# A change to a kernel

A Trainium2 kernel in raw Bass. Each change is traced through the code before it is run; then its result is given, and at the end why.

## The inputs

The reference program's inputs, by name, type and shape:

~~~text
x: float32 [1, 2048, 256]
ctx_1024: float32 [1, 1601, 256]
mask_BxSxS2_ik0: int32 [1, 2048, 1601]
g_xattn: float32 [2]
g_ffn: float32 [2]
L0_xattn_wq: float32 [256, 256]
L0_xattn_bq: float32 [256]
L0_xattn_wk: float32 [256, 256]
L0_xattn_bk: float32 [256]
L0_xattn_wv: float32 [256, 256]
L0_xattn_bv: float32 [256]
L0_xattn_wo: float32 [256, 256]
L0_xattn_bo: float32 [256]
L0_ffn_w1s: float32 [256, 1024]
L0_ffn_w2s: float32 [256, 1024]
L0_ffn_w3s: float32 [1024, 256]
L0_ffn_W1: float32 [8, 256, 1024]
L0_ffn_W2: float32 [8, 256, 1024]
L0_ffn_W3: float32 [8, 1024, 256]
L0_ffn_Wg: float32 [256, 8]
L1_xattn_wq: float32 [256, 256]
L1_xattn_bq: float32 [256]
L1_xattn_wk: float32 [256, 256]
L1_xattn_bk: float32 [256]
L1_xattn_wv: float32 [256, 256]
L1_xattn_bv: float32 [256]
L1_xattn_wo: float32 [256, 256]
L1_xattn_bo: float32 [256]
L1_ffn_W_gate_router: float32 [256, 8]
L1_ffn_expert_bias: float32 [8]
L1_ffn_Wg: float32 [8, 256, 192]
L1_ffn_Wu: float32 [8, 256, 192]
L1_ffn_Wd: float32 [8, 192, 256]
L1_ffn_Wg_s: float32 [256, 192]
L1_ffn_Wu_s: float32 [256, 192]
L1_ffn_Wd_s: float32 [192, 256]
~~~

## The kernel

This version passes the check below. Parts that the changes do not touch are left out, as marked.

~~~python
from contextlib import ExitStack
import concourse.bass as bass
from concourse import mybir
F32 = mybir.dt.float32
BF16 = mybir.dt.bfloat16
I32 = mybir.dt.int32
ALU = mybir.AluOpType
ACT = mybir.ActivationFunctionType
AX = mybir.AxisListType
P = 128
T = 2048
D = 256
S = 1601
H = 16
DK = D // H
DB = D // P
QT = T // P
KT = -(-S // P)
CH = 512
NC = T // CH
HALF = 1024
PART = 3
ROWS = 6 * DK
AUG = ROWS + PART
PIECES = [(0, 401), (401, 400), (801, 400), (1201, 400)]
VW = 32
NEG = -float(2 ** 100)
WINDOW = CH
E = 8
RING = 3
assert sum(n for _, n in PIECES) == S
def keys_of(kt):
    return min(P, S - kt * P)
def wait(eng, sem, value, apart=False):
# ... lines 35 to 41 left out
class Scope:
    used = []
    def __init__(self, nc, ctx, stage):
        self.nc, self.ctx, self.stage = nc, ctx, stage
    def sb(self, name, shape, dt):
        return self.ctx.enter_context(self.nc.sbuf_tensor(f"{self.stage}_{name}", shape, dt))
    def ps(self, name, shape, dt):
        return self.ctx.enter_context(self.nc.psum_tensor(f"{self.stage}_{name}", shape, dt))
    def sem(self, name):
        made = self.ctx.enter_context(self.nc.semaphore(f"{self.stage}_{name}"))
        Scope.used.append(made.num)
        return made
def clear_semaphores(nc):
# ... lines 55 to 62 left out
    with nc.Block() as block:
        @block.gpsimd
        def _(pool):
            for first, end in runs:
                pool.sem_clear(range(first, end))
def make_constants(nc, io, const):
    with ExitStack() as ctx:
        sc = Scope(nc, ctx, "const")
        filled, made, gates_in, gated = sc.sem("filled"), sc.sem("made"), sc.sem("gates_in"), sc.sem("gated")
        raw = sc.sb("raw_gates", [P, 4], F32)
        block = ctx.enter_context(nc.Block())
        @block.gpsimd
        def _(pool):
            pool.memset(const["ident"][:, :], 0.0).then_inc(filled, 1)
            pool.memset(const["ident_bf"][:, :], 0.0).then_inc(filled, 1)
            for n, m in enumerate((const["ident"], const["ident_bf"])):
                pool.wait_ge(filled, n + 1)
# ... lines 80 to 90 stand in the diff
        def _(sp):
            for n, g in enumerate(("g_xattn", "g_ffn")):
                sp.dma_start(raw[:, 2 * n:2 * n + 2],
                             io[g].rearrange("(a n) -> a n", a=1).broadcast_to([P, 2])).then_inc(gates_in, 16)
        @block.scalar
# ... lines 96 to 108 stand in the diff
        c_t = sc.sb("c_t", [P, DB, S], F32)
        wk_t = sc.sb("wk_t", [P, 2, DB, D], F32)
        wv_t = sc.sb("wv_t", [P, DB, 2, D], F32)
        bv = sc.sb("bv", [P, 2, D], F32)
# ... lines 113 to 164 stand in the diff
                    for eb in range(DB):
# ... lines 166 to 244 stand in the diff
    dve.tensor_tensor(rest, full, parts[0], ALU.subtract).then_inc(split, 1)
    dve.wait_ge(split, base + 2)
    dve.tensor_copy(parts[1], rest).then_inc(split, 1)
    dve.wait_ge(split, base + 3)
    dve.tensor_tensor(rest, rest, parts[1], ALU.subtract).then_inc(split, 1)
    dve.wait_ge(split, base + 4)
    dve.tensor_copy(parts[2], rest).then_inc(split, 1)
class Keys:
    def __init__(self, first, size, pieces, late, maxima_at):
        self.first, self.S, self.pieces = first, size, pieces
        self.KT = -(-size // P)
# ... lines 256 to 258 left out
        self.sums_at = min(late + 2, self.KT - 1)
        assert sum(n for _, n in pieces) == size and self.KT % RING == 1
    def keys_of(self, kt):
# ... lines 262 to 329 stand in the diff
        KT = keys.KT
        FIRST = min(8, KT)
        turn = [sc.ps(f"turn{n}", [P, 2 * FIRST * P], BF16) for n in range(2)]
        cut, turned, copied = sc.sem("cut"), sc.sem("turned"), sc.sem("copied")
        block = ctx.enter_context(nc.Block())
        kl = keys.keys_of(KT - 1)
# ... lines 336 to 338 left out
        def _(dve):
            if not whole:
                for t in range(QT):
                    dve.tensor_copy(mask_q[:, t], mask_all[:, t, keys.slice(0, keys.S)]).then_inc(cut, 1)
        @block.tensor
        def _(pe):
            for t in range(QT):
                if not whole:
                    pe.wait_ge(cut, t + 1)
                if t >= 2:
                    pe.wait_ge(copied, len(runs) * (t - 1))
                for kt in range(KT):
                    kn = keys.keys_of(kt)
                    last = pe.transpose(turn[t % 2][0:kn, kt * P:(kt + 1) * P], mask_q[:, t, kt * P:kt * P + kn],
                                        const["ident_bf"][:, :])
                last.then_inc(turned, 1)
        @block.scalar
        def _(act):
            for t in range(QT):
                act.wait_ge(turned, t + 1)
                src = turn[t % 2][:, :].rearrange("p (k q) -> p k q", q=P)
                for p, a, b in runs:
                    act.activation(mask_k[0:p, a:b, t * P:(t + 1) * P], src[0:p, a:b], ACT.Copy).then_inc(copied, 1)
def normalise(nc, const, stage, src, x_nt, x_n):
    with ExitStack() as ctx:
        sc = Scope(nc, ctx, stage)
        LD = 4
# ... lines 366 to 371 left out
        bank = [sc.ps(f"bank{n}", [P, CH], F32) for n in range(4)]
        landed = [sc.sem(f"landed{n}") for n in range(LD)]
        counted, spread, stable, rooted, inverted = (sc.sem(n) for n in ("counted", "spread", "stable", "rooted", "inverted"))
        scaled, turned = sc.sem("scaled"), sc.sem("turned")
        copied = [sc.sem("copied_dve"), sc.sem("copied_act")]
        block = ctx.enter_context(nc.Block())
        x_tiles = src.rearrange("(t p) d -> p t d", p=P)
        per = QT // LD
        @block.sync
        def _(sp):
            for n in range(LD):
                sp.dma_start(x_in[:, n * per:(n + 1) * per], x_tiles[:, n * per:(n + 1) * per]).then_inc(landed[n], 16)
# ... lines 384 to 407 left out
        def _(act):
            act.wait_ge(stable, 1)
            act.activation(std[:, :], var[:, :], ACT.Sqrt).then_inc(rooted, 1)
            for n in range(1, QT // 2, 2):
                copy_out(n, lambda o, i: act.activation(o, i, ACT.Copy), act)
        @block.tensor
        def _(pe):
            for n in range(QT // 2):
                if n >= 4:
                    pe.wait_ge(copied[n % 2], (n - 4) // 2 + 1)
                for t in (2 * n, 2 * n + 1):
                    pe.wait_ge(scaled, t + 1)
                    for b in range(DB):
# ... lines 421 to 437 stand in the diff
                if n >= 4:
                    pe.wait_ge(added, n - 3)
                for db in range(DB):
# ... lines 441 to 463 stand in the diff
    tail_rows = S - (KT - 1) * P
    with ExitStack() as ctx:
        sc = Scope(nc, ctx, f"attend{l}_{KT}")
        k_st = sc.sb("k_st", [AUG, RING, S], BF16)
        q_st = sc.sb("q_st", [AUG, RING, T], BF16)
# ... lines 469 to 472 left out
        junk = sc.sb("junk", [P, RING, PIECES[0][1]], BF16)
        m_rest = sc.sb("m_rest", [QT, P], F32)
        m_part = sc.sb("m_part", [QT, RING, PART, P], BF16)
        o_sb = sc.sb("o_sb", [P, CH], F32)
        inv_sum = sc.sb("inv_sum", [P, RING, NC, NC], F32)
        s_bank = [sc.ps(f"s_bank{n}", [P, HALF], F32) for n in range(2)]
        p_bank = [sc.ps(f"p_bank{n}", [P, CH], F32) for n in range(RING)]
# ... lines 480 to 485 stand in the diff
        entry_ready = sc.sem("entry_ready")
        entry_done = sc.sem("entry_done")
        max_ready = sc.sem("max_ready")
# ... lines 489 to 495 left out
        block = ctx.enter_context(nc.Block())
        LOADS = 9
# ... lines 498 to 540 left out
        def _(sp):
            def load(h, slot):
                ch = bass.ds(h * DK, DK)
                for g, n in GROUPS_K:
                    sp.dma_start(k_st[g * DK:(g + n) * DK, slot], scratch["k"][l, 0:n, ch, keys.slice(0, S)]).then_inc(stack_in[slot], 16)
                for g, n in GROUPS_Q:
                    sp.dma_start(q_st[g * DK:(g + 1) * DK, slot], scratch["q"][n, ch, :]).then_inc(stack_in[slot], 16)
            load(0, 0)
            for kt in range(KT):
                if kt == KT - 1 and tail_rows < P:
# ... lines 551 to 556 stand in the diff
                    prev = (slot - 1) % RING
                    for n in range(PART):
                        sp.dma_start(q_st[ROWS + n:ROWS + n + 1, prev].rearrange("a (t q) -> a t q", q=P),
# ... lines 560 to 566 left out
            for i in range(4):
                body(i, i % RING, True, i >= 2, i >= 1)
            with sp.Fori(4, H - RING, RING) as j:
                for u in range(RING):
# ... lines 571 to 576 stand in the diff
                pool.memset(values[:, KT - 1], 0.0).then_inc(tail_zero, 1)
                pool.wait_ge(tail_zero, 1)
            pool.memset(k_st[ROWS:AUG, :, :], 1.0).then_inc(fixed, 1)
# ... lines 580 to 590 left out
        def _(pe):
            pe.wait_ge(fixed, 3)
            def entry(i, slot, what, n):
                wait(pe, entry_done, entries_before(i) + (n - RING + 1))
                bank = bank_of(i, n)
# ... lines 596 to 603 left out
                else:
                    t, c = divmod(what, NP)
                    k0, kn = PIECES[c]
# ... lines 607 to 609 left out
            def scores(h, hs, kt, half):
                kn = keys_of(kt)
# ... lines 612 to 679 left out
        def _(dve):
# ... lines 681 to 691 left out
            def split_max(i, prev, n):
                wait(dve, entry_ready, entries_before(i) + (n + 1))
                turned = bank_of(i, n)[0:QT, 0:P]
# ... lines 695 to 703 left out
            def norm(i, slot, n):
# ... lines 705 to 709 left out
                dve.tensor_tensor(out, sums[:, :, :, 0:DK], inv_sum[:, slot].unsqueeze(3).to_broadcast([P, NC, NC, DK]),
                                  ALU.mult).then_inc(entry_done, 1)
            def body(i, slot, mx, tail, fresh):
# ... lines 713 to 721 left out
                if mx:
                    wait(dve, entry_done, entries_before(i) + many)
                    dve.tensor_reduce(row_max[:, slot, :], piece_max[:, slot], AX.X, ALU.max).then_inc(max_ready, 1)
            iterations(dve, body)
# ... lines 726 to 756 stand in the diff
        x_in = sc.sb("x_in", [P, QT, D], F32)
        a_t = sc.sb("a_t", [P, DB, T], F32)
        biased = sc.sb("biased", [P, 2, D], F32)
# ... lines 760 to 763 left out
        landed, marked, turned = sc.sem("landed"), sc.sem("marked"), sc.sem("turned")
        copied = sc.sem("copied")
        ready, with_bias, added, stored = sc.sem("ready"), sc.sem("with_bias"), sc.sem("added"), sc.sem("stored")
        block = ctx.enter_context(nc.Block())
        last_head = (H - 1) % RING
        @block.sync
        def _(sp):
            sp.dma_start(x_in[:, :, :], x_src.rearrange("(t p) d -> p t d", p=P)).then_inc(landed, 16)
            for n in range(4):
                sp.wait_ge(added, 4 * (n + 1))
                sp.dma_start(x_dst.rearrange("(t p) d -> p t d", p=P)[:, 4 * n:4 * n + 4],
                             x_out[:, 4 * n:4 * n + 4]).then_inc(stored, 16)
            sp.wait_ge(stored, 64)
# ... lines 777 to 799 left out
        def _(act):
            for n in range(QT // 2):
                act.wait_ge(turned, n + 1)
                act.activation(a_t[:, :, 2 * n * P:2 * (n + 1) * P].rearrange("p b (t q) -> p t b q", t=2),
                               t_bank[n % 4][:, :].rearrange("p (t b q) -> p t b q", t=2, b=DB), ACT.Copy)\
                    .then_inc(copied, 1)
# ... lines 806 to 839 left out
def route_and_share(nc, io, const, scratch, m, x_nt, x_n, acc, place, weight, slot_expert, resident=None):
    l, F, FW, FT, NS, K = m.l, m.F, m.FW, m.FT, m.NS, m.K
    with ExitStack() as ctx:
        sc = Scope(nc, ctx, f"share{l}")
# ... lines 844 to 846 left out
        bias = sc.sb("bias", [P, E], F32)
# ... lines 848 to 854 left out
        total = sc.sb("total", [P, QT, E], F32)
        count = sc.sb("count", [P, E], F32)
        over = sc.sb("over", [P, E, QT], F32)
        slots = sc.sb("slots", [P, E], F32)
        ends = sc.sb("ends", [P, 2, E], F32)
        start = sc.sb("start", [P, E], F32)
        row = sc.sb("row", [P, QT, E], F32)
# ... lines 862 to 872 left out
        router_in, w_in = sc.sem("router_in"), sc.sem("w_in")
# ... lines 874 to 880 left out
        block = ctx.enter_context(nc.Block())
        tiles = [(c, f) for c in range(NC) for f in range(FT)]
# ... lines 883 to 900 left out
        def _(pool):
            pool.wait_ge(placed, K)
            for k in range(K):
                for t in range(QT):
                    pool.indirect_dma_start(scratch["sorted"][l][:, :],
                                            bass.IndirectOffsetOnAxis(ap=place[:, k, t:t + 1], axis=0),
                                            x_n[:, t], None).then_inc(scattered, 16)
            pool.wait_ge(scattered, 16 * K * QT)
# ... lines 909 to 943 left out
        def _(act):
            act.wait_ge(logits_ready, 1)
            act.activation(scores[:, :, :], r_bank[:, :, :], ACT.Copy if l == 0 else ACT.Sigmoid).then_inc(logits_act, 1)
            for n, (c, f) in enumerate(tiles):
                act.wait_ge(gate_up[0], n + 1)
                if n >= 2:
                    act.wait_ge(hid_ready, n - 1)
                act.activation(g_act[:, n % 2], a_bank[n % 2][0:FW, :], m.func).then_inc(activated, 1)
# ... lines 952 to 1043 left out
        sc = Scope(nc, ctx, f"slots{l}")
        w_up = sc.sb("w_up", [P, 2, 2, DB, F], F32)
        w_dn = sc.sb("w_dn", [FW, 2, FT, D], F32)
        rows = sc.sb("rows", [P, 2, D], F32)
# ... lines 1048 to 1067 left out
        block = ctx.enter_context(nc.Block())
        assert NS % 2 == 1
        first = lambda s, n=1: isinstance(s, int) and s < n
# ... lines 1071 to 1249 left out
        sc = Scope(nc, ctx, f"slots{l}")
        rows = sc.sb("rows", [P, NS, D], F32)
# ... lines 1252 to 1263 left out
        block = ctx.enter_context(nc.Block())
# ... lines 1265 to 1279 left out
            tiles = scratch["sorted"][l].rearrange("(t p) d -> p t d", p=P)
# ... lines 1281 to 1390 left out
def collect(nc, const, scratch, m, acc, place, weight, x_src, x_dst):
    l, K = m.l, m.K
    with ExitStack() as ctx:
        sc = Scope(nc, ctx, f"collect{l}")
        back = sc.sb("back", [P, K, QT, D], F32)
        x_in = sc.sb("x_in", [P, QT, D], F32)
        x_landed, summed, final, stored = sc.sem("x_landed"), sc.sem("summed"), sc.sem("final"), sc.sem("stored")
        gathered = const["gathered"][l]
        block = ctx.enter_context(nc.Block())
        @block.gpsimd
        def _(pool):
            for t in range(QT):
                for k in range(K):
                    pool.indirect_dma_start(back[:, k, t], None, scratch["back"][l][:, :],
                                            bass.IndirectOffsetOnAxis(ap=place[:, k, t:t + 1], axis=0))\
                        .then_inc(gathered[t], 16)
            for t in range(QT):
                pool.wait_ge(gathered[t], 16 * K)
        @block.sync
        def _(sp):
            sp.dma_start(x_in[:, :, :], x_src.rearrange("(t p) d -> p t d", p=P)).then_inc(x_landed, 16)
            for n in range(4):
                sp.wait_ge(final, 4 * (n + 1))
                sp.dma_start(x_dst.rearrange("(t p) d -> p t d", p=P)[:, 4 * n:4 * n + 4],
                             acc[:, 4 * n:4 * n + 4]).then_inc(stored, 16)
            sp.wait_ge(stored, 64)
        @block.vector
        def _(dve):
            dve.wait_ge(x_landed, 16)
            for t in range(QT):
# ... lines 1421 to 1428 left out
                dve.scalar_tensor_tensor(out=acc[:, t], in0=acc[:, t], scalar=const["gates"][:, 2 + l:3 + l],
                                         in1=x_in[:, t], op0=ALU.mult, op1=ALU.add).then_inc(final, 1)
def flamingo_kernel(nc, io, out):
    Scope.used.clear()
    scratch = {
        "k": nc.dram_tensor("k_parts", [2, PART, D, S], BF16, kind="Internal").ap(),
        "q": nc.dram_tensor("q_parts", [PART, D, T], BF16, kind="Internal").ap(),
        "v": nc.dram_tensor("v_rows", [2, S, D], F32, kind="Internal").ap(),
        "sorted": [nc.dram_tensor(f"sorted{l}", [Moe(l).NS * P, D], F32, kind="Internal").ap() for l in range(2)],
        "back": [nc.dram_tensor(f"back{l}", [Moe(l).NS * P, D], F32, kind="Internal").ap() for l in range(2)],
    }
    x_mid = [nc.dram_tensor(f"x_mid{n}", [T, D], F32, kind="Internal").ap() for n in range(3)]
    x_of = [io["x"][0]] + x_mid + [out[0]]
    with ExitStack() as ctx:
        sc = Scope(nc, ctx, "keep")
# ... lines 1444 to 1450 stand in the diff
            "gates": sc.sb("gates", [P, 4], F32),
            "wq_t": sc.sb("wq_t", [P, 2, DB, D], F32), "wo_t": sc.sb("wo_t", [P, 2, DB, D], F32),
            "bqk": sc.sb("bqk", [P, 4 * DB], F32),
# ... lines 1454 to 1475 stand in the diff
            with ExitStack() as part:
                keep = Scope(nc, part, f"keep_f{l}")
                m = Moe(l)
                acc = keep.sb("acc", [P, QT, D], F32)
                place, weight = keep.sb("place", [P, m.K, QT], I32), keep.sb("weight", [P, m.K, QT], F32)
# ... lines 1481 to 1485 left out
                with ExitStack() as rows:
                    keep_x = Scope(nc, rows, f"keep_x{l}")
                    x_nt, x_n = keep_x.sb("x_nt", [P, DB, T], F32), keep_x.sb("x_n", [P, QT, D], F32)
# ... lines 1489 to 1500 left out
def kernel(**inputs):
# ... lines 1502 to 1506 left out
    arrays, io = {}, {}
# ... lines 1508 to 1510 left out
        io[name] = nc.dram_tensor(f"in_{name}_dram", a.shape, _mybir.dt.from_np(a.dtype), kind="ExternalInput").ap()
    (shape, dtype), = _OUTS
# ... lines 1513 to 1516 left out
~~~

## The check

Each version is built for the chip and then run in the instruction-level simulator with its race detector on. The run must end, and the outputs must be finite and agree with the reference within bounds. A version can fail by a data race, a semaphore race, a deadlock, NaN or inf, wrong values, a read of memory that it has not written, or a refusal by the build. The simulator fills memory that was never written with NaN and refuses most reads of bytes that still belong to an earlier tile.

## Change 1, to the kernel above

~~~diff
--- before.py
+++ after.py
@@ -80,11 +80,12 @@
                 pool.affine_select(out=m[:, :], in_=m[:, :], compare_op=ALU.not_equal, fill=1.0, base=0,
                                    pattern=[[-1, P]], channel_multiplier=1).then_inc(made, 1)
             pool.memset(const["ones"][:, :], 1.0).then_inc(filled, 1)
+            pool.memset(const["zeros"][:, :], 0.0).then_inc(made, 1)
             pool.memset(const["earlier"][:, :], 1.0).then_inc(filled, 1)
             pool.wait_ge(filled, 4)
             pool.affine_select(out=const["earlier"][:, :], in_=const["earlier"][:, :], compare_op=ALU.is_gt, fill=0.0,
                                base=0, pattern=[[1, P]], channel_multiplier=-1).then_inc(made, 1)
-            pool.wait_ge(made, 3)
+            pool.wait_ge(made, 4)
             for n in range(const["number"].shape[1]):
                 pool.memset(const["number"][:, n:n + 1], float(n)).then_inc(made, 1)
         @block.sync
@@ -96,13 +97,12 @@
         def _(act):
             act.wait_ge(gates_in, 32)
             act.activation(const["gates"][:, :], raw[:, :], ACT.Tanh).then_inc(gated, 1)
-def prepare_context(nc, io, const, scratch):
+def prepare_context(nc, io, const, scratch, mask_q, unseen):
     with ExitStack() as ctx:
         sc = Scope(nc, ctx, "ctx")
-        names = [f"L{l}_xattn_w{w}" for l in range(2) for w in "qkvo"]
-        NW = len(names)
-        ZR = 4
-        zeros = sc.sb("zeros", [P, ZR, D], F32)
+        order = "vkqo"
+        names = [f"L{l}_xattn_w{w}" for w in order for l in range(2)]
+        NW, LOADS, VR = len(names), 4, 4
         w_nat = sc.sb("w_nat", [P, NW, DB, D], F32)
         b_nat = sc.sb("b_nat", [2 * DB * 2, P], F32)
         c_nat = sc.sb("c_nat", [P, KT, D], F32)
@@ -113,52 +113,67 @@
         k_full = sc.sb("k_full", [P, DB, S], F32)
         k_rest = sc.sb("k_rest", [P, DB, S], F32)
         k_part = sc.sb("k_part", [P, PART, DB, S], BF16)
-        v_out = sc.sb("v_out", [P, KT, 2, D], F32)
-        bank = [sc.ps(f"bank{n}", [P, CH], F32) for n in range(8)]
-        w_in, b_in, c_in, bv_in = sc.sem("w_in"), sc.sem("b_in"), sc.sem("c_in"), sc.sem("bv_in")
+        v_out = sc.sb("v_out", [P, VR, 2, D], F32)
+        raw = sc.sb("raw", [P, 2, S], I32)
+        tile_sum = sc.sb("tile_sum", [P, S], BF16)
+        ones = sc.sb("ones", [P, 1], BF16)
+        bank = [sc.ps(f"bank{n}", [P, CH], F32) for n in range(4)]
+        w_in = [sc.sem(f"w_in_{w}") for w in order]
+        b_in, bv_in = sc.sem("b_in"), sc.sem("bv_in")
+        c_in = [sc.sem(f"c_in{n}") for n in range(LOADS)]
         turned, copied = sc.sem("turned"), sc.sem("copied")
+        b_turned, b_copied = sc.sem("b_turned"), sc.sem("b_copied")
         c_turned, c_copied = sc.sem("c_turned"), sc.sem("c_copied")
         k_ready, k_copied = sc.sem("k_ready"), sc.sem("k_copied")
         v_ready, v_added = sc.sem("v_ready"), sc.sem("v_added")
-        split, stored = sc.sem("split"), sc.sem("stored")
-        zeroed, cleared = sc.sem("zeroed"), sc.sem("cleared")
+        v_stored = [sc.sem(f"v_stored{n}") for n in range(VR)]
+        split = sc.sem("split")
+        k_stored = [sc.sem(f"k_stored{b}") for b in range(DB)]
+        landed = [sc.sem("landed0"), sc.sem("landed1")]
+        made, merged, one_made = sc.sem("made"), sc.sem("merged"), sc.sem("one_made")
         block = ctx.enter_context(nc.Block())
-        KCH = PIECES
+        units = [(l, b) for l in range(2) for b in range(DB)]
+        chunks = [(l, b, c) for l, b in units for c in range(len(PIECES))]
+        per = -(-(KT - 1) // LOADS)
         @block.gpsimd
         def _(pool):
-            pool.memset(zeros[:, :, :], 0.0).then_inc(zeroed, 1)
+            pool.memset(ones[:, :], 1.0).then_inc(one_made, 1)
+            pool.wait_ge(made, 1)
+            pool.tensor_copy(tile_sum[:, :], mask_q[:, 0]).then_inc(merged, 1)
+            for t in range(1, QT):
+                pool.wait_ge(made, t + 1)
+                pool.wait_ge(merged, t)
+                pool.tensor_tensor(tile_sum[:, :], tile_sum[:, :], mask_q[:, t], ALU.add).then_inc(merged, 1)
         @block.sync
         def _(sp):
+            def load_mask(t):
+                if t >= 2:
+                    sp.wait_ge(made, t - 1)
+                sp.dma_start(raw[:, t % 2], io["mask_BxSxS2_ik0"][0, t * P:(t + 1) * P, :]).then_inc(landed[t % 2], 16)
             for n, name in enumerate(names):
-                sp.dma_start(w_nat[:, n], io[name].rearrange("(b p) d -> p b d", p=P)).then_inc(w_in, 16)
-            for n, name in enumerate(["L0_xattn_bq", "L0_xattn_bk", "L1_xattn_bq", "L1_xattn_bk"]):
-                sp.dma_start(b_nat[DB * n:DB * n + DB, :], io[name].rearrange("(b p) -> b p", p=P)).then_inc(b_in, 16)
-            sp.wait_ge(zeroed, 1)
-            clears = 0
-            for rows in scratch["sorted"]:
-                tiles = rows.rearrange("(t p) d -> p t d", p=P)
-                for t in range(0, tiles.shape[1], ZR):
-                    n = min(ZR, tiles.shape[1] - t)
-                    sp.dma_start(tiles[:, t:t + n], zeros[:, 0:n]).then_inc(cleared, 16)
-                    clears += 1
-            for l in range(2):
+                sp.dma_start(w_nat[:, n], io[name].rearrange("(b p) d -> p b d", p=P)).then_inc(w_in[n // 2], 16)
+                if n == 3:
+                    load_mask(0)
+                    load_mask(1)
+            for kt in range(KT):
+                kn = keys_of(kt)
+                sp.wait_ge(v_added, kt + 1)
+                sp.dma_start(scratch["v"][:, kt * P:kt * P + kn, :].rearrange("l p d -> p l d"), v_out[0:kn, kt % VR])\
+                    .then_inc(v_stored[kt % VR], 16)
+                load_mask(kt + 2)
+            load_mask(QT - 1)
+            for n, (l, b) in enumerate(units):
                 for part in range(PART):
-                    sp.wait_ge(split, 5 * l + (1, 3, 5)[part])
-                    for b in range(DB):
-                        sp.dma_start(scratch["k"][l, part, b * P:(b + 1) * P, :], k_part[:, part, b]).then_inc(stored, 16)
-            sp.wait_ge(v_added, KT)
-            for l in range(2):
-                sp.dma_start(scratch["v"][l, 0:(KT - 1) * P, :].rearrange("(t p) d -> p t d", p=P),
-                             v_out[:, 0:KT - 1, l]).then_inc(stored, 16)
-                sp.dma_start(scratch["v"][l, (KT - 1) * P:S, :], v_out[0:keys_of(KT - 1), KT - 1, l]).then_inc(stored, 16)
-            sp.wait_ge(stored, 16 * (2 * PART * DB + 4))
-            sp.wait_ge(cleared, 16 * clears)
-        def k_tiles():
-            return [(l, b, c) for l in range(2) for b in range(DB) for c in range(len(KCH))]
+                    sp.wait_ge(split, 5 * n + (1, 3, 5)[part])
+                    sp.dma_start(scratch["k"][l, part, b * P:(b + 1) * P, :], k_part[:, part, b]).then_inc(k_stored[b], 16)
+            for n in range(VR):
+                sp.wait_ge(v_stored[n], 16 * len(range(n, KT, VR)))
+            for b in range(DB):
+                sp.wait_ge(k_stored[b], 16 * 2 * PART)
         @block.tensor
         def _(pe):
-            pe.wait_ge(w_in, 16 * NW)
-            for n in range(NW):
+            def turn_weight(n):
+                pe.wait_ge(w_in[n // 2], 32)
                 if n >= 2:
                     pe.wait_ge(copied, n - 1)
                 for db in range(DB):
@@ -166,79 +181,107 @@
                         last = pe.transpose(bank[n % 2][:, db * D + eb * P:db * D + (eb + 1) * P],
                                             w_nat[:, n, eb, db * P:(db + 1) * P], const["ident"][:, :])
                 last.then_inc(turned, 1)
-            pe.wait_ge(b_in, 64)
-            last = pe.transpose(bank[2][:, 0:4 * DB], b_nat[:, :], const["ident"][0:4 * DB, 0:4 * DB]).then_inc(turned, 1)
-            pe.wait_ge(c_in, 32)
             for kt in range(KT):
+                load = min(kt // per, LOADS - 1)
+                pe.wait_ge(c_in[load], 16 if load < LOADS - 1 else 32)
                 if kt >= 2:
                     pe.wait_ge(c_copied, kt - 1)
                 kn = keys_of(kt)
                 for db in range(DB):
-                    last = pe.transpose(bank[4 + kt % 2][:, db * P:db * P + kn], c_nat[0:kn, kt, db * P:(db + 1) * P],
+                    last = pe.transpose(bank[2 + kt % 2][:, db * P:db * P + kn], c_nat[0:kn, kt, db * P:(db + 1) * P],
                                         const["ident"][0:kn, 0:kn])
                 last.then_inc(c_turned, 1)
-            pe.wait_ge(copied, NW + 1)
+            pe.wait_ge(b_in, 64)
+            pe.transpose(unseen[:, 0:4 * DB], b_nat[:, :], const["ident"][0:4 * DB, 0:4 * DB]).then_inc(b_turned, 1)
+            for n in range(4):
+                turn_weight(n)
+            pe.wait_ge(copied, 2)
             pe.wait_ge(c_copied, KT)
-            for n, (l, b, c) in enumerate(k_tiles()):
-                if n >= 2:
-                    pe.wait_ge(k_copied, n - 1)
-                k0, kn = KCH[c]
-                for db in range(DB):
-                    last = pe.matmul(bank[n % 2][:, 0:kn], wk_t[:, l, db, b * P:(b + 1) * P], c_t[:, db, k0:k0 + kn],
-                                     start=(db == 0), stop=(db == DB - 1))
-                last.then_inc(k_ready, 1)
             for kt in range(KT):
                 if kt >= 2:
                     pe.wait_ge(v_added, kt - 1)
                 kn = keys_of(kt)
                 for db in range(DB):
-                    last = pe.matmul(bank[6 + kt % 2][0:kn, :], c_t[:, db, kt * P:kt * P + kn],
+                    last = pe.matmul(bank[2 + kt % 2][0:kn, :], c_t[:, db, kt * P:kt * P + kn],
                                      wv_t[:, db].rearrange("p l d -> p (l d)"), start=(db == 0), stop=(db == DB - 1))
                 last.then_inc(v_ready, 1)
+            pe.wait_ge(copied, 4)
+            for n, (l, b, c) in enumerate(chunks):
+                if n >= 2:
+                    pe.wait_ge(k_copied, n - 1)
+                k0, kn = PIECES[c]
+                for db in range(DB):
+                    last = pe.matmul(bank[n % 2][:, 0:kn], wk_t[:, l, db, b * P:(b + 1) * P], c_t[:, db, k0:k0 + kn],
+                                     start=(db == 0), stop=(db == DB - 1))
+                last.then_inc(k_ready, 1)
+            pe.wait_ge(k_copied, len(chunks))
+            for n in range(4, NW):
+                turn_weight(n)
+            pe.wait_ge(one_made, 1)
+            pe.wait_ge(b_copied, 1)
+            pe.wait_ge(merged, QT)
+            for k0 in range(0, S, CH):
+                kn = min(CH, S - k0)
+                pe.matmul(unseen[0:1, k0:k0 + kn], ones[:, :], tile_sum[:, k0:k0 + kn], start=True, stop=True)
         @block.scalar
         def _(act):
-            act.dma_start(c_nat[:, 0:KT - 1], io["ctx_1024"][0, 0:(KT - 1) * P, :].rearrange("(t p) d -> p t d", p=P))\
-                .then_inc(c_in, 16)
-            act.dma_start(c_nat[0:keys_of(KT - 1), KT - 1], io["ctx_1024"][0, (KT - 1) * P:S, :]).then_inc(c_in, 16)
+            for n in range(LOADS):
+                a, b = n * per, min((n + 1) * per, KT - 1)
+                act.dma_start(c_nat[:, a:b], io["ctx_1024"][0, a * P:b * P, :].rearrange("(t p) d -> p t d", p=P))\
+                    .then_inc(c_in[n], 16)
+            act.dma_start(c_nat[0:keys_of(KT - 1), KT - 1], io["ctx_1024"][0, (KT - 1) * P:S, :])\
+                .then_inc(c_in[LOADS - 1], 16)
+            for n, name in enumerate(["L0_xattn_bq", "L0_xattn_bk", "L1_xattn_bq", "L1_xattn_bk"]):
+                act.dma_start(b_nat[DB * n:DB * n + DB, :], io[name].rearrange("(b p) -> b p", p=P)).then_inc(b_in, 16)
             for l in range(2):
                 for dst, name in ((bv[:, l], f"L{l}_xattn_bv"), (const["bo"][:, l], f"L{l}_xattn_bo")):
                     act.dma_start(dst, io[name].rearrange("(a n) -> a n", a=1).broadcast_to([P, D])).then_inc(bv_in, 16)
-            for n in range(NW):
-                l, w = divmod(n, 4)
-                dst = (const["wq_t"][:, l], wk_t[:, l], wv_t[:, :, l], const["wo_t"][:, l])[w]
+            def copy_weight(n):
+                w, l = divmod(n, 2)
+                dst = (wv_t[:, :, l], wk_t[:, l], const["wq_t"][:, l], const["wo_t"][:, l])[w]
                 act.wait_ge(turned, n + 1)
                 act.activation(dst, bank[n % 2][:, :].rearrange("p (b d) -> p b d", b=DB), ACT.Copy).then_inc(copied, 1)
-            act.wait_ge(turned, NW + 1)
-            act.activation(const["bqk"][:, :], bank[2][:, 0:4 * DB], ACT.Copy).then_inc(copied, 1)
-            act.wait_ge(copied, NW + 1)
-            for n, (l, b, c) in enumerate(k_tiles()):
-                k0, kn = KCH[c]
+            act.wait_ge(b_turned, 1)
+            act.activation(const["bqk"][:, :], unseen[:, 0:4 * DB], ACT.Copy).then_inc(b_copied, 1)
+            for n in range(4):
+                copy_weight(n)
+            act.wait_ge(b_copied, 1)
+            for n, (l, b, c) in enumerate(chunks):
+                k0, kn = PIECES[c]
                 act.wait_ge(k_ready, n + 1)
-                if c == 0 and b == 0 and l == 1:
-                    act.wait_ge(split, 2)
+                if c == 0 and l == 1:
+                    act.wait_ge(split, 5 * b + 2)
                 act.activation(k_full[:, b, k0:k0 + kn], bank[n % 2][:, 0:kn], ACT.Identity,
                                bias=const["bqk"][:, (2 * l + 1) * DB + b:(2 * l + 1) * DB + b + 1]).then_inc(k_copied, 1)
+            for n in range(4, NW):
+                copy_weight(n)
         @block.vector
         def _(dve):
+            def convert(t):
+                dve.wait_ge(landed[t % 2], 16 * (t // 2 + 1))
+                dve.tensor_scalar(mask_q[:, t], raw[:, t % 2], 0.0, NEG, ALU.is_equal, ALU.mult).then_inc(made, 1)
             for kt in range(KT):
                 kn = keys_of(kt)
                 dve.wait_ge(c_turned, kt + 1)
                 dve.tensor_copy(c_t[:, :, kt * P:kt * P + kn],
-                                bank[4 + kt % 2][:, 0:DB * P].rearrange("p (b k) -> p b k", b=DB)[:, :, 0:kn])\
+                                bank[2 + kt % 2][:, 0:DB * P].rearrange("p (b k) -> p b k", b=DB)[:, :, 0:kn])\
                     .then_inc(c_copied, 1)
-            def split_keys(l):
-                dve.wait_ge(k_copied, 2 * 4 * (l + 1))
-                if l:
-                    dve.wait_ge(stored, 16 * PART * DB)
-                split_parts(dve, k_full[:, :, :], k_rest[:, :, :], [k_part[:, n] for n in range(PART)], split, 5 * l)
-            split_keys(0)
             dve.wait_ge(bv_in, 64)
-            split_keys(1)
             for kt in range(KT):
                 kn = keys_of(kt)
                 dve.wait_ge(v_ready, kt + 1)
-                dve.tensor_tensor(v_out[0:kn, kt].rearrange("p l d -> p (l d)"), bank[6 + kt % 2][0:kn, :],
+                if kt >= VR:
+                    dve.wait_ge(v_stored[kt % VR], 16 * (kt // VR))
+                dve.tensor_tensor(v_out[0:kn, kt % VR].rearrange("p l d -> p (l d)"), bank[2 + kt % 2][0:kn, :],
                                   bv[0:kn].rearrange("p l d -> p (l d)"), ALU.add).then_inc(v_added, 1)
+                convert(kt)
+            for t in range(KT, QT):
+                convert(t)
+            for n, (l, b) in enumerate(units):
+                dve.wait_ge(k_copied, len(PIECES) * (n + 1))
+                if l:
+                    dve.wait_ge(k_stored[b], 16 * PART)
+                split_parts(dve, k_full[:, b], k_rest[:, b], [k_part[:, part, b] for part in range(PART)], split, 5 * n)
 def split_parts(dve, full, rest, parts, split, base):
     dve.tensor_copy(parts[0], full).then_inc(split, 1)
     dve.wait_ge(split, base + 1)
@@ -262,68 +305,31 @@
         return min(P, self.S - kt * P)
     def slice(self, k0, size):
         return slice(k0, k0 + size) if isinstance(self.first, int) else bass.ds(self.first + k0, size)
-def scan_mask(nc, io, const, mask_q, window):
-    with ExitStack() as ctx:
-        sc = Scope(nc, ctx, "scan")
-        RAW = 3
-        raw = sc.sb("raw", [P, RAW, S], I32)
-        ones = sc.sb("ones", [P, 1], BF16)
-        key_int = sc.sb("key_int", [1, S], I32)
-        key = sc.sb("key", [1, S], F32)
-        unseen = sc.sb("unseen", [1, 2, S], F32)
-        junk = sc.sb("junk", [1, 2, S], F32)
-        ends = sc.sb("ends", [1, 4], F32)
-        total = sc.ps("total", [1, 4 * CH], F32)
-        landed = [sc.sem(f"landed{n}") for n in range(RAW)]
-        made, one_made, summed, numbered, stepped = (sc.sem(n) for n in ("made", "one_made", "summed", "numbered", "stepped"))
-        FAR = 4096.0
-        block = ctx.enter_context(nc.Block())
-        @block.sync
-        def _(sp):
-            for t in range(QT):
-                if t >= RAW:
-                    sp.wait_ge(made, t - RAW + 1)
-                sp.dma_start(raw[:, t % RAW], io["mask_BxSxS2_ik0"][0, t * P:(t + 1) * P, :])\
-                    .then_inc(landed[t % RAW], 16)
-        @block.gpsimd
-        def _(pool):
-            pool.memset(ones[:, :], 1.0).then_inc(one_made, 1)
-            pool.iota(key_int[:, :], pattern=[[1, S]], base=0, channel_multiplier=0).then_inc(numbered, 1)
-            pool.wait_ge(numbered, 1)
-            pool.tensor_copy(key[:, :], key_int[:, :]).then_inc(numbered, 1)
-        @block.tensor
-        def _(pe):
-            pe.wait_ge(one_made, 1)
-            for t in range(QT):
-                pe.wait_ge(made, t + 1)
-                for k0 in range(0, S, CH):
-                    kn = min(CH, S - k0)
-                    last = pe.matmul(total[:, k0:k0 + kn], ones[:, :], mask_q[:, t, k0:k0 + kn], start=(t == 0),
-                                     stop=(t == QT - 1))
-            last.then_inc(summed, 1)
-        @block.vector
-        def _(dve):
-            for t in range(QT):
-                dve.wait_ge(landed[t % RAW], 16 * (t // RAW + 1))
-                dve.tensor_scalar(mask_q[:, t], raw[:, t % RAW], 0.0, NEG, ALU.is_equal, ALU.mult).then_inc(made, 1)
-            dve.wait_ge(summed, 1)
-            dve.wait_ge(numbered, 2)
-            for n in range(2):
-                dve.tensor_scalar(unseen[:, n], total[:, 0:S], NEG * (T - 0.5), (-FAR, FAR)[n], ALU.is_lt, ALU.mult)\
-                    .then_inc(stepped, 1)
-            dve.wait_ge(stepped, 2)
-            dve.tensor_tensor(junk[:, 0], unseen[:, 0], key[:, :], ALU.add).then_inc(stepped, 1)
-            dve.tensor_tensor(junk[:, 1], unseen[:, 1], key[:, :], ALU.add).then_inc(stepped, 1)
-            dve.wait_ge(stepped, 4)
-            dve.tensor_reduce(ends[:, 0:1], junk[:, 1], AX.X, ALU.min).then_inc(stepped, 1)
-            dve.tensor_reduce(ends[:, 1:2], junk[:, 0], AX.X, ALU.max).then_inc(stepped, 1)
-            dve.wait_ge(stepped, 6)
-            dve.tensor_scalar(ends[:, 2:3], ends[:, 0:1], float(S - WINDOW), None, ALU.min).then_inc(stepped, 1)
-            dve.wait_ge(stepped, 7)
-            dve.scalar_tensor_tensor(out=ends[:, 3:4], in0=ends[:, 2:3], scalar=float(WINDOW), in1=ends[:, 1:2],
-                                     op0=ALU.add, op1=ALU.is_gt).then_inc(stepped, 1)
-            dve.wait_ge(stepped, 8)
-            dve.tensor_copy(window[:, :], ends[:, 2:4]).then_inc(stepped, 1)
+FAR = 4096.0
+def number_seen(pool, row_in, row, key_int, key, score, numbered, scored):
+    pool.iota(key_int[:, :], pattern=[[1, S]], base=0, channel_multiplier=0).then_inc(numbered, 1)
+    pool.wait_ge(numbered, 1)
+    pool.tensor_copy(key[:, :], key_int[:, :]).then_inc(numbered, 1)
+    pool.wait_ge(row_in, 1)
+    for n, far in enumerate((FAR, -FAR)):
+        pool.tensor_scalar(score[:, n], row[:, :], NEG * (T - 0.5), far, ALU.is_lt, ALU.mult).then_inc(numbered, 1)
+    pool.wait_ge(numbered, 4)
+    for n in range(2):
+        pool.tensor_tensor(score[:, n], score[:, n], key[:, :], ALU.add).then_inc(scored, 1)
+def find_window(dve, score, ends, window, scored, stepped):
+    first, last, start, fits, room = (ends[:, n:n + 1] for n in range(5))
+    dve.wait_ge(scored, 2)
+    dve.tensor_reduce(first, score[:, 0], AX.X, ALU.min).then_inc(stepped, 1)
+    dve.tensor_reduce(last, score[:, 1], AX.X, ALU.max).then_inc(stepped, 1)
+    dve.wait_ge(stepped, 2)
+    dve.tensor_scalar(start, first, float(S - WINDOW), None, ALU.min).then_inc(stepped, 1)
+    dve.wait_ge(stepped, 3)
+    dve.scalar_tensor_tensor(out=room, in0=start, scalar=float(WINDOW), in1=last, op0=ALU.add, op1=ALU.subtract)\
+        .then_inc(stepped, 1)
+    dve.wait_ge(stepped, 4)
+    dve.tensor_scalar(fits, room, 0.0, None, ALU.is_gt).then_inc(stepped, 1)
+    dve.wait_ge(stepped, 5)
+    dve.tensor_copy(window[:, :], ends[:, 2:4]).then_inc(stepped, 1)
 def prepare_mask(nc, const, keys, mask_all, mask_q, mask_k):
     with ExitStack() as ctx:
         sc = Scope(nc, ctx, f"mask{keys.KT}")
@@ -421,17 +427,28 @@
                         last = pe.transpose(bank[n % 4][:, ((t % 2) * DB + b) * P:((t % 2) * DB + b + 1) * P],
                                             x_n[:, t, b * P:(b + 1) * P], const["ident"][:, :])
                 last.then_inc(turned, 1)
-def project_queries(nc, const, scratch, l, x_nt):
+def project_queries(nc, const, scratch, l, x_nt, unseen=None, window=None):
     with ExitStack() as ctx:
         sc = Scope(nc, ctx, f"q{l}")
         full = sc.sb("full", [P, DB, T], F32)
         rest = sc.sb("rest", [P, DB, T], F32)
         part = sc.sb("part", [P, PART, DB, T], BF16)
+        bias = sc.sb("bias", [P, DB], F32)
         bank = [sc.ps(f"bank{n}", [P, CH], F32) for n in range(4)]
         ready, added, split, stored = sc.sem("ready"), sc.sem("added"), sc.sem("split"), sc.sem("stored")
+        bias_ready, numbered, scored, stepped = (sc.sem(n) for n in ("bias_ready", "numbered", "scored", "stepped"))
+        if unseen is not None:
+            key_int, key, score = sc.sb("key_int", [1, S], I32), sc.sb("key", [1, S], F32), sc.sb("score", [1, 2, S], F32)
+            row, row_in = sc.sb("row", [1, S], F32), sc.sem("row_in")
+            ends = sc.sb("ends", [1, 5], F32)
         block = ctx.enter_context(nc.Block())
         tiles = [(b, c) for b in range(DB) for c in range(NC)]
+        halves = [(b, c) for b in range(DB) for c in range(0, NC, 2)]
         scale = float(DK) ** -0.5
+        @block.gpsimd
+        def _(pool):
+            if unseen is not None:
+                number_seen(pool, row_in, row, key_int, key, score, numbered, scored)
         @block.tensor
         def _(pe):
             for n, (b, c) in enumerate(tiles):
@@ -441,23 +458,33 @@
                     last = pe.matmul(bank[n % 4][:, :], const["wq_t"][:, l, db, b * P:(b + 1) * P],
                                      x_nt[:, db, c * CH:(c + 1) * CH], start=(db == 0), stop=(db == DB - 1))
                 last.then_inc(ready, 1)
+        @block.scalar
+        def _(act):
+            if unseen is not None:
+                act.activation(row[:, :], unseen[0:1, 0:S], ACT.Copy).then_inc(row_in, 1)
+            act.activation(bias[:, :], const["bqk"][:, 2 * l * DB:(2 * l + 1) * DB], ACT.Copy, scale=scale)\
+                .then_inc(bias_ready, 1)
+            act.wait_ge(bias_ready, 1)
+            for n, (b, c) in enumerate(tiles):
+                act.wait_ge(ready, n + 1)
+                act.activation(full[:, b, c * CH:(c + 1) * CH], bank[n % 4][:, :], ACT.Identity, bias=bias[:, b:b + 1],
+                               scale=scale).then_inc(added, 1)
         @block.vector
         def _(dve):
-            for n, (b, c) in enumerate(tiles):
-                dve.wait_ge(ready, n + 1)
-                dve.tensor_scalar(full[:, b, c * CH:(c + 1) * CH], bank[n % 4][:, :],
-                                  const["bqk"][:, 2 * l * DB + b:2 * l * DB + b + 1], scale, ALU.add, ALU.mult)\
-                    .then_inc(added, 1)
-            for b in range(DB):
-                dve.wait_ge(added, NC * (b + 1))
-                split_parts(dve, full[:, b], rest[:, b], [part[:, n, b] for n in range(PART)], split, 5 * b)
+            for n, (b, c) in enumerate(halves):
+                at = slice(c * CH, (c + 2) * CH)
+                dve.wait_ge(added, 2 * (n + 1))
+                split_parts(dve, full[:, b, at], rest[:, b, at], [part[:, k, b, at] for k in range(PART)], split, 5 * n)
+            if unseen is not None:
+                find_window(dve, score, ends, window, scored, stepped)
         @block.sync
         def _(sp):
-            for b in range(DB):
-                for n in range(PART):
-                    sp.wait_ge(split, 5 * b + (1, 3, 5)[n])
-                    sp.dma_start(scratch["q"][n, b * P:(b + 1) * P, :], part[:, n, b]).then_inc(stored, 16)
-            sp.wait_ge(stored, 16 * DB * PART)
+            for n, (b, c) in enumerate(halves):
+                at = slice(c * CH, (c + 2) * CH)
+                for k in range(PART):
+                    sp.wait_ge(split, 5 * n + (1, 3, 5)[k])
+                    sp.dma_start(scratch["q"][k, b * P:(b + 1) * P, at], part[:, k, b, at]).then_inc(stored, 16)
+            sp.wait_ge(stored, 16 * len(halves) * PART)
 def attend(nc, const, scratch, l, keys, attn, row_max, mask_q=None, mask_k=None):
     masked = mask_q is not None
     S, KT, LATE, PIECES, NP, keys_of = keys.S, keys.KT, keys.late, keys.pieces, len(keys.pieces), keys.keys_of
@@ -480,6 +507,7 @@
         o_bank = sc.ps("o_bank", [P, CH], F32)
         stack_in = [sc.sem(f"stack_in{n}") for n in range(RING)]
         values_in = sc.sem("values_in")
+        cleared = sc.sem("cleared")
         tail_zero = sc.sem("tail_zero")
         fixed = sc.sem("fixed")
         v_ready = sc.sem("v_ready")
@@ -551,6 +579,14 @@
                     sp.wait_ge(tail_zero, 1)
                 sp.dma_start(values[0:keys_of(kt), kt], scratch["v"][l, keys.slice(kt * P, keys_of(kt)), :])\
                     .then_inc(values_in, 16)
+            clears = 0
+            for tiles in scratch["sorted"] if l == 0 else []:
+                count = tiles.shape[0] // P
+                for t in range(0, count, 8):
+                    n = min(8, count - t)
+                    sp.dma_start(tiles[t * P:(t + n) * P, :].rearrange("(t p) d -> p t d", p=P),
+                                 const["zeros"][:, :].unsqueeze(1).to_broadcast([P, n, D])).then_inc(cleared, 16)
+                    clears += 1
             def body(i, slot, mx, tail, fresh):
                 if fresh:
                     wait(sp, max_split, i * 3)
@@ -571,6 +607,8 @@
                     body(j + u, (4 + u) % RING, True, True, True)
             for i in range(H - RING, H + 1):
                 body(i, i % RING, True, True, True)
+            if clears:
+                sp.wait_ge(cleared, 16 * clears)
         @block.gpsimd
         def _(pool):
             if tail_rows < P:
@@ -726,31 +764,26 @@
 def enter_branch(nc):
     for eng in (nc.sync, nc.gpsimd, nc.tensor, nc.scalar, nc.vector):
         eng.nop(nofuse=True)
-def attend_masked(nc, io, const, scratch, everything, attn, row_max):
-    with ExitStack() as part:
-        sc = Scope(nc, part, "keep_mask")
-        mask_all = sc.sb("mask_all", [P, QT, S], BF16)
-        window = sc.sb("window", [1, 2], I32)
-        scan_mask(nc, io, const, mask_all, window)
-        start = nc.values_load(window[0:1, 0:1], min_val=0, max_val=S - WINDOW)
-        fits = nc.values_load(window[0:1, 1:2], min_val=0, max_val=1)
-        clear_semaphores(nc)
-        with nc.If(fits == 1):
-            enter_branch(nc)
-            with ExitStack() as masks:
-                keys = Keys(start, WINDOW, [(0, WINDOW)], 2, (0, 2))
-                sm = Scope(nc, masks, "window")
-                mask_q, mask_k = sm.sb("mask_q", [P, QT, keys.S], BF16), sm.sb("mask_k", [P, keys.KT, T], BF16)
-                prepare_mask(nc, const, keys, mask_all, mask_q, mask_k)
-                attend(nc, const, scratch, 0, keys, attn, row_max, mask_q, mask_k)
-        with nc.Else():
-            enter_branch(nc)
-            with ExitStack() as masks:
-                sm = Scope(nc, masks, "everything")
-                mask_k = sm.sb("mask_k", [P, KT, T], BF16)
-                prepare_mask(nc, const, everything, mask_all, mask_all, mask_k)
-                attend(nc, const, scratch, 0, everything, attn, row_max, mask_all, mask_k)
-        clear_semaphores(nc)
+def attend_masked(nc, const, scratch, everything, attn, row_max, mask_all, window):
+    start = nc.values_load(window[0:1, 0:1], min_val=0, max_val=S - WINDOW)
+    fits = nc.values_load(window[0:1, 1:2], min_val=0, max_val=1)
+    clear_semaphores(nc)
+    with nc.If(fits == 1):
+        enter_branch(nc)
+        with ExitStack() as masks:
+            keys = Keys(start, WINDOW, [(0, WINDOW)], 2, (0, 2))
+            sm = Scope(nc, masks, "window")
+            mask_q, mask_k = sm.sb("mask_q", [P, QT, keys.S], BF16), sm.sb("mask_k", [P, keys.KT, T], BF16)
+            prepare_mask(nc, const, keys, mask_all, mask_q, mask_k)
+            attend(nc, const, scratch, 0, keys, attn, row_max, mask_q, mask_k)
+    with nc.Else():
+        enter_branch(nc)
+        with ExitStack() as masks:
+            sm = Scope(nc, masks, "everything")
+            mask_k = sm.sb("mask_k", [P, KT, T], BF16)
+            prepare_mask(nc, const, everything, mask_all, mask_all, mask_k)
+            attend(nc, const, scratch, 0, everything, attn, row_max, mask_all, mask_k)
+    clear_semaphores(nc)
 def project_out(nc, const, l, attn, row_max, x_src, x_dst):
     with ExitStack() as ctx:
         sc = Scope(nc, ctx, f"out{l}")
@@ -1444,7 +1477,7 @@
         const = {
             "ident": sc.sb("ident", [P, P], F32), "ident_bf": sc.sb("ident_bf", [P, P], BF16),
             "number": sc.sb("number", [P, Moe(1).NS], F32),
-            "ones": sc.sb("ones", [P, P], F32),
+            "ones": sc.sb("ones", [P, P], F32), "zeros": sc.sb("zeros", [P, D], F32),
             "earlier": sc.sb("earlier", [P, P], F32),
             "scattered": [ctx.enter_context(nc.semaphore(f"scattered{l}")) for l in range(2)],
             "gathered": [[ctx.enter_context(nc.semaphore(f"gathered{l}_{t}")) for t in range(QT)] for l in range(2)],
@@ -1454,22 +1487,27 @@
             "bo": sc.sb("bo", [P, 2, D], F32),
         }
         make_constants(nc, io, const)
-        prepare_context(nc, io, const, scratch)
+        everything = Keys(0, S, PIECES, 4, (1, 2))
         for l in range(2):
             if l:
                 clear_semaphores(nc)
             with ExitStack() as part:
-                keep = Scope(nc, part, f"keep_q{l}")
-                x_nt, x_n = keep.sb("x_nt", [P, DB, T], F32), keep.sb("x_n", [P, QT, D], F32)
-                normalise(nc, const, f"norm_q{l}", x_of[2 * l], x_nt, x_n)
-                project_queries(nc, const, scratch, l, x_nt)
-            with ExitStack() as part:
-                sp = Scope(nc, part, f"keep_a{l}")
-                attn = sp.sb("attn", [P, QT, D], F32)
-                row_max = sp.sb("row_max", [P, RING, QT], F32)
-                everything = Keys(0, S, PIECES, 4, (1, 2))
+                layer = Scope(nc, part, f"keep_a{l}")
+                mask_all = unseen = window = None
                 if l == 0:
-                    attend_masked(nc, io, const, scratch, everything, attn, row_max)
+                    mask_all, window = layer.sb("mask_all", [P, QT, S], BF16), layer.sb("window", [1, 2], I32)
+                with ExitStack() as queries:
+                    keep = Scope(nc, queries, f"keep_q{l}")
+                    if l == 0:
+                        unseen = keep.ps("unseen", [P, 4 * CH], F32)
+                        prepare_context(nc, io, const, scratch, mask_all, unseen)
+                    x_nt, x_n = keep.sb("x_nt", [P, DB, T], F32), keep.sb("x_n", [P, QT, D], F32)
+                    normalise(nc, const, f"norm_q{l}", x_of[2 * l], x_nt, x_n)
+                    project_queries(nc, const, scratch, l, x_nt, unseen, window)
+                attn = layer.sb("attn", [P, QT, D], F32)
+                row_max = layer.sb("row_max", [P, RING, QT], F32)
+                if l == 0:
+                    attend_masked(nc, const, scratch, everything, attn, row_max, mask_all, window)
                 else:
                     attend(nc, const, scratch, l, everything, attn, row_max)
                 project_out(nc, const, l, attn, row_max, x_of[2 * l], x_of[2 * l + 1])
~~~

### Trace

1. Hunks in diff order.
- `make_constants`: a `zeros` memset increments `made`; the wait becomes `made` 4.
- `prepare_context`: weights reordered to "vkqo"; `bank` cut from 8 to 4; `v_out` becomes a ring of 4; mask load and conversion, `tile_sum` and `unseen` move in; new semaphores `w_in[4]`, `c_in[4]`, `b_turned`, `b_copied`, `v_stored[4]`, `k_stored[2]`, `landed[2]`, `made`, `merged`, `one_made`.
- `scan_mask` is replaced by `number_seen` and `find_window`.
- `project_queries`: bias add goes to ScalarE, splitting is by halves, window search added.
- `attend`: clears `sorted` for layer 0 (`cleared`).
- `attend_masked` and `flamingo_kernel`: scopes rearranged.

2. Constants. `made` counts two ident selects, the zeros memset and the `earlier` select, which is 4, and all precede the wait. `filled` still reaches 4 from ident, ident_bf, ones and earlier. `zeros` is read only in `attend`, blocks later.

3. PSUM. `unseen` is [128, 2048] fp32, 8 KiB, four banks. With four `bank` tensors in `prepare_context`, four in `normalise` and four in `project_queries`, each stage uses exactly eight. `unseen` closes with `queries`, before `attend`.

4. SBUF. `prepare_context` per partition: 16384 + 512 + 13312 + 12808 + 4096 + 4096 + 2048 + 12808 + 12808 + 19212 + 8192 + 12808 + 3202, about 122 KB; `mask_all` 51232 and about 14 KB of constants give about 187 KB. The Trainium skill's SBUF page puts the usable space at about 208 KiB, so it fits. `project_queries` comes to about 89 + 33 + 51 + 14 KB, similar. `attend` grows by 1 KiB of `zeros`; its total rests on lines left out.

5. Context load. `per` = ceil(12/4) = 3; loads cover tiles 0-2, 3-5, 6-8, 9-11, and the tail shares `c_in[3]`. kt = 12 gives load min(4, 3) = 3 and waits 32, both DMAs in full. The same holds for `w_in[n // 2]`: n = 2w + l, two DMAs, wait 32. `copy_weight` decodes `divmod(n, 2)` into (wv, wk, wq, wo), matching "vkqo".

6. Does bank reuse on TensorE hold? Context transposes use bank 2 + kt%2 behind `c_copied` kt - 1. Weights 0-3 use bank n%2; n = 2 waits `copied` 1, n = 3 waits 2. V matmuls reuse banks 2 and 3 after `c_copied` 13 and `copied` 2, so both wv halves are in place. K chunks reuse banks 0 and 1 after `copied` 4. Weights 4-7 come after `k_copied` 16; n = 6 waits `copied` 5, the copy of weight 4. No two engines meet in one bank.

7. Bias in `unseen` bank 0: transposed after `b_in` 64, read by ScalarE, and the later column-sum matmul into that bank waits `b_copied` 1. That closes it.

8. V ring and mask ring for a cycle. SP at kt waits `v_added` kt+1, stores slot kt%4, then `load_mask(kt+2)` waits `made` kt+1. VectorE at kt adds V, then `convert(kt)` waits for load kt, issued at SP trip kt-2 (or up front for 0 and 1). At kt = 4 VectorE waits `v_stored[0]` 16, issued at trip 0. At kt = 12 SP loads mask tile 14 and then tile 15 after `made` 14. Converts 13, 14 and 15 follow. `landed[15 % 2]` waits 16 * 8 = 128, and eight odd tiles exist. No cycle, and each `landed` or `v_stored` semaphore has one DMA in flight, so partial increments cannot mislead; the skill's DMA page warns of exactly that sharing.

9. Final V waits: range(n, 13, 4) has 4, 3, 3, 3 members, matching the stores. The tail stores rows 0:65 of slot 0, which the add at kt = 12 wrote.

10. Keys. Units 0..3 are (0,0), (0,1), (1,0), (1,1). VectorE waits `k_copied` 4(n+1). Unit 2 overwrites `k_part[:, :, 0]` after `k_stored[0]` 48, the full count of its three layer-0 stores. ScalarE overwrites `k_full[:, b]` for layer 1 after `split` 5b+2, past the subtraction that last reads it. ScalarE then depends on VectorE splits, which depend on converts and SP loads only; SP reaches the key stores after load 15. This drains.

11. Mask sum. Pool at t waits `made` t+1 and `merged` t; the last gives `merged` 16. Each element is -2^100 times a count of at most 16, exact in bf16. The ones matmul sums 128 rows in fp32, up to 2048 * 2^100, exact. Chunks at 0, 512, 1024, 1536 (65 columns) each stay in one bank. TensorE waits `merged` 16 and `one_made`.

12. Who orders the `unseen` matmul before ScalarE's `row` copy? No semaphore; two block ends lie between. Printed code already hands data across blocks this way: `x_nt`, written by copies in `normalise`, is read by TensorE in `project_queries` with no wait. The block end carries it.

13. Legality of the search. Pool cannot touch PSUM, so the row passes through ScalarE into SBUF `row`; columns 0:1601 of partition 0 are all written. `row_in` 1 gates Pool. `numbered` goes 1, 2, 3, 4, and the adds wait for 4, covering `key` and both scores. `scored` 2 gates VectorE.

14. Is the window the same? Score 0 adds +4096 to unseen keys, and its minimum is the first seen; score 1 subtracts 4096, and its maximum is the last. room = start + 512 - last, and fits = room > 0, the old `is_gt`. `ends[:, 2:4]` is start then fits, copied after `stepped` 5.

15. Queries. scale = 16^-0.5 = 0.25, so scale*x + scale*b equals the former (x + b)*scale, with exact scaling. `bias_ready` is waited. TensorE's `added` n-3 now comes from ScalarE, in tile order. Half n covers tiles 2n and 2n+1, gated by `added` 2(n+1); 12 stores give 192, as waited. In layer 1 the Pool body is empty, as `prepare_mask`'s VectorE body already is when `whole`.

16. Clearing `sorted`: in layer 0 each branch runs one `attend`, so the zeros are written for both layers before any scatter, and `sp.wait_ge(cleared, 16 * clears)` waits for the full count. Repeating this source in its middle dim, as `unsqueeze(1).to_broadcast([P, n, D])` does, is allowed for a DMA. The old `zeroed` wait belonged to the removed local tile.

17. Semaphores before the first clear rise by about 13, below the 256 on the core, of which some are reserved, with those visible. `clear_semaphores` still runs after the last use of `window`'s producers; its body is partly left out.

18. Weighing: no step left a fault. The riskiest access is the read of `unseen` across blocks, closed by the block end as in step 12; the bf16 merge on Pool is next, closed by its exact counts. Small doubt remains over the builder's view of the bf16 add and over the unseen `attend` total. The forecast is a pass.

Verdict before the run: it passes the check (chance of passing: 80 in 100).

### Result

The version passed the check.

## Why change 1 passed

A near version failed with a semaphore race:

~~~text
SemaphoreRace: PE (I-313) waits for semaphore $147 ctx_c_in3 >= 16, which can be met by Activation (I-475) (incremented it to 16) and also by Activation (I-476) (incremented it to 32): on hardware the wait may pass after either.
~~~

From that version to this one:

~~~diff
--- before.py
+++ after.py
@@ -183,5 +183,6 @@
                 last.then_inc(turned, 1)
             for kt in range(KT):
-                pe.wait_ge(c_in[kt // per if kt < KT - 1 else LOADS - 1], 16 if kt < KT - 1 else 32)
+                load = min(kt // per, LOADS - 1)
+                pe.wait_ge(c_in[load], 16 if load < LOADS - 1 else 32)
                 if kt >= 2:
                     pe.wait_ge(c_copied, kt - 1)
~~~

The place that could most easily break is the context load. `per` is 3, so tiles 9, 10 and 11 have `kt // per` equal to 3, and `c_in[3]` also receives the tail load, `.then_inc(c_in[LOADS - 1], 16)`. Two DMAs that nothing orders against each other therefore raise one semaphore, to 16 and then to 32.

The near version waited `16 if kt < KT - 1 else 32`, so tiles 9 to 11 waited for 16 on that shared semaphore. The message names it: `ctx_c_in3 >= 16` can be met by I-475 and also by I-476, two Activation instructions; in the printed code only the two loads just named increment that semaphore.

In the passing version `load = min(kt // per, LOADS - 1)` and `16 if load < LOADS - 1 else 32` make every tile on `c_in[3]`, 9 to 12, wait for 32, the sum of both. `c_in[0]` to `c_in[2]` have one DMA each, so 16 is exact there.

The deciding rule fits the message: where a wait can be met by one DMA's increment and also by another's, the increment that the wait does not count must be ordered after the wait or after the increments that the wait counts. The Trainium skill's DMA page supports it: with two DMAs in flight on one semaphore, a wait can pass before the intended data has fully landed. Harm on a chip from the near version was not run.

The trace in hindsight. The forecast was right. Step 5 decided it, with "the tail shares `c_in[3]`" and "waits 32, both DMAs in full". It worked out only kt = 12. The risky trips are kt = 9, 10 and 11, whose `load` is also 3 and which also wait 32; the trace did not write them out.

In step 10, "converts and SP loads only" is too narrow: the splits that ScalarE waits for also wait for `k_copied` 4 and 8, as that step says itself, but earlier ScalarE trips supply those counts, so it still drains.

Step 12's claim that the block end orders the `unseen` matmul before ScalarE's read was an inference from neighbouring code. Step 4's view of the `attend` total and step 17's `clear_semaphores` rested on lines left out. The pass settles, for the build and the simulator, the doubts of step 18: the bf16 add on Pool and the space for `attend`.

To carry over. When a load is cut into several DMAs with one semaphore each and a tail DMA joins the last one, ordered neither after that one's DMA nor after the waits for it, choose each wait's value by the semaphore it waits on, so that every trip on the shared semaphore waits for the full sum, and write out the trips just before the tail.
